# A change to a kernel

A Trainium2 kernel in raw Bass. Each change is traced through the code before it is run; then its result is given, and at the end why.

## The inputs

From the reference program:

~~~python
kernel_name = 'mk_adj_resnorm_d4_adj_128_c7d676'
~~~

The reference program's inputs, by name, type and shape:

~~~text
x: float32 [2708, 128]
adj: float32 [2708, 2708]
L0_gnn_W: float32 [128, 128]
L0_gnn_a: float32 [256, 1]
L1_gnn_W: float32 [128, 128]
L1_gnn_b: float32 [128]
L2_gnn_W: float32 [128, 128]
L2_gnn_a: float32 [64]
L3_gnn_msg_w: float32 [128, 256]
L3_gnn_msg_b: float32 [128]
L3_gnn_upd_w: float32 [128, 256]
L3_gnn_upd_b: float32 [128]
L3_gnn_ln_w: float32 [128]
L3_gnn_ln_b: float32 [128]
~~~

## The kernel

This version passes the check below. Parts that the changes do not touch are left out, as marked.

~~~python
from contextlib import ExitStack
import concourse.bass as bass
from concourse import mybir
F32 = mybir.dt.float32
BF16 = mybir.dt.bfloat16
I32 = mybir.dt.int32
U32 = mybir.dt.uint32
ALU = mybir.AluOpType
ACT = mybir.ActivationFunctionType
AX = mybir.AxisListType
P = 128
D = 128
HEADS, HD = 4, 32
SLOPE = 0.2
EPS = 1e-5
NEG_INF = 9.0e15
BANK = 512
NB = 22
SEGS = 8
SEG = 340
W2 = D + HEADS
RING = 8
ROWS = 2
EARLY = 4
FIRST = 5
AHEAD = 15
LATE = 14
TAIL = 7
TAIL1 = 6
TOP = 7
CAP = 4
EDGE = 2 * 64 + 65
LISTED = EDGE + 128
EW = LISTED + 128
GROUPS2 = [(0, 4), (4, 4), (8, 4), (12, 4), (16, 3), (19, 2), (21, 1)]
QUEUE3 = 6
MSLOTS = 10
SUMS = 7 - CAP
LEAD3 = 3
PAIRS = 11
PAIR, SECOND = 246, 120
OWN = (SECOND, PAIR - SECOND)
KM, KO = 14, 24
O1, O2, O3 = 2 * D + 1, D + HEADS, 3 * D
W3 = D
def wait_apart(eng, always, waits):
    waits = [(s, v if isinstance(v, int) else eng.to_reg(v)) for s, v in waits if not (isinstance(v, int) and v == 0)]
    eng.wait_ge(always, 1)
    for s, v in waits:
        eng.wait_ge(s, v)
class Steps:
    def __init__(self, eng, sem, per_call=0, always=None):
        self.eng, self.sem, self.per_call, self.always = eng, sem, per_call, always
        self.base, self.count = 0, 0
    def call(self, n):
        assert self.count in (0, self.per_call), self.count
        self.base, self.count = n * self.per_call, 0
    def done(self, instruction, apart=False):
        instruction.then_inc(self.sem, 1)
        self.count += 1
        if apart:
            wait_apart(self.eng, self.always, [(self.sem, self.base + self.count)])
        else:
            self.eng.wait_ge(self.sem, self.base + self.count)
def build(nc, x, xT, adj, adjT, w0, w0T, a0, w1T, b1, w2, w2T, a2, wsT, wdT, msg_b, u1T, u2T, upd_b, ln_w, ln_b, out):
    N = x.shape[0]
    LAST = N - P * (NB - 1)
    assert N == PAIR * (PAIRS - 1) + SECOND + P and 0 < LAST < P and SEGS * SEG >= N > (SEGS - 1) * SEG
    def dram(name, shape):
        return nc.dram_tensor(name, shape, F32).ap()
    near0 = dram("near0", (N, D))
    own1 = dram("own1", (N, O1))
    near2, near2f = dram("near2", (N, W2)), dram("near2f", (N, D))
    own2 = dram("own2", (N, O2))
    near3 = dram("near3", (N, W3))
    own3 = dram("own3", (N, O3))
    epem = [dram(f"e{c}", (N, 1)) for c in range(2)]
    sj = [dram(f"sj{c}", (N, 1)) for c in range(HEADS)]
    ctx = ExitStack()
    with ctx:
        def sb(name, shape, dt=F32, life=ctx):
            return life.enter_context(nc.sbuf_tensor(name, shape, dt))
        def sem(name):
            return ctx.enter_context(nc.semaphore(name))
        def flat(buffer, at, n, w):
            return buffer[:, :, :].rearrange("p a b -> p (a b)")[:, at:at + n * w].rearrange("p (n w) -> p n w", w=w)
        def rn(n):
            return P if n < NB - 1 else LAST
        chunks = [(c, min(BANK, N - c)) for c in range(0, N, BANK)]
        CH = len(chunks)
# ... lines 91 to 95 left out
        others, before = sb("others", [P, P]), sb("before", [P, P])
        owned = sb("owned", [P, NB])
        iota = sb("iota", [P, CAP * P])
        places = sb("places", [P, SEGS * 8])
        offs = sb("offs", [P, SEGS * 8])
        ecol = sb("ecol", [P, CAP])
# ... lines 102 to 115 left out
        T8, diag = sb("T8", [P, NB, 8]), sb("diag", [P, NB])
        IX = sb("IX", [P, NB, TOP], I32)
        posf = sb("posf", [P, NB, TOP])
# ... lines 119 to 147 left out
        accT = sb("accT", [P, 2, BANK], life=life)
        tt = sb("tt", [P, 2, 4, D], life=life)
        xcT = sb("xcT", [P, 2, BANK], life=life)
# ... lines 151 to 154 left out
        look = sb("look", [P, TOP, SEGS * 8], life=life)
        found = sb("found", [P, TOP], life=life)
# ... lines 157 to 167 left out
        G3 = sb("G3", [P, QUEUE3, TOP + 1, D], life=life)
        Go = sb("Go", [P, 2, CAP, D], life=life)
        agg = sb("agg", [P, 2, D], life=life)
        msgo, aggS = sb("msgo", [P, 2, CAP, D], life=life), sb("aggS", [P, 2, 2 * P], life=life)
        hh, xb = sb("hh", [P, 2, D], life=life), sb("xb", [P, 2, D], life=life)
        t3, yo = sb("t3", [P, 2, D], life=life), sb("yo", [P, 2, 2, D], life=life)
        A = sb("A", [P, CAP, 2 * P], life=life)
        E2 = sb("E2", [P, NB, EW], life=life)
        more = sb("more", [P, 2, NB, SEGS * 8], life=life)
        M = sb("M", [P, MSLOTS, CAP * P], life=life)
        Mh = sb("Mh", [P, 2, CAP * P], life=life)
        listed = sb("listed", [P, CAP, EDGE], life=life)
        ownL = sb("ownL", [P, 2, CAP, D], life=life)
        entry, erow = sb("entry", [P, 11, CAP, 2], life=life), sb("erow", [P, 11, CAP], life=life)
        IO = sb("IO", [P, 11, CAP], I32, life=life)
        life.close()
        life = ExitStack()
        g_xT = sb("g_xT", [P, N], life=life)
        u1_b = sb("u1_b", [P, N], life=life)
        junk = sb("junk", [P, N], life=life)
        grows = sb("grows", [P, 4, N], life=life)
        cols = sb("cols", [P, 2, N], life=life)
        G = sb("G", [P, KO, W2], life=life)
        prodg = sb("prodg", [P, KO, D], life=life)
        zero = sb("zero", [1, P + BANK], life=life)
        a0g = sb("a0g", [P, 2], life=life)
        wag, wa1 = sb("wag", [P, 2, P], life=life), sb("wa1", [P, 2], life=life)
        xo = sb("xo", [P, D], life=life)
        Z, rz, gnmx = sb("Z", [P, HEADS], life=life), sb("rz", [P, HEADS], life=life), sb("gnmx", [P, HEADS], life=life)
        zz, ez, ge = sb("zz", [P, 4], life=life), sb("ez", [P, 2], life=life), sb("ge", [P, 2], life=life)
        dpos, dsum = sb("dpos", [P, 1], life=life), sb("dsum", [P, 1], life=life)
        t, t2 = sb("t", [P, D], life=life), sb("t2", [P, D], life=life)
        gst6, gmv, gstd, grstd = (sb("gst6", [P, 6], life=life), sb("gmv", [P, 2], life=life), sb("gstd", [P, 2], life=life),
                                  sb("grstd", [P, 1], life=life))
        xTb, hwm, o1 = sb("xTb", [P, P], life=life), sb("hwm", [P, D], life=life), sb("o1", [P, O1], life=life)
        in2, in3 = sb("in2", [P, O2], life=life), sb("in3", [P, O3], life=life)
        n3t, o3, yt = sb("n3t", [P, W3], life=life), sb("o3", [P, O3], life=life), sb("yt", [P, D], life=life)
        st6g, mvg = sb("st6g", [P, PAIRS, 6], life=life), sb("mvg", [P, NB, 2], life=life)
        stdg, rstdg = sb("stdg", [P, NB], life=life), sb("rstdg", [P, NB], life=life)
        tg, x2T = sb("tg", [P, PAIRS, D], life=life), sb("x2T", [P, PAIRS, D], life=life)
        life.close()
        GP = PAIRS
        own1_all = flat(grows, 0, NB, O1)
        n2t = flat(grows, NB * O1, NB, W2)
        o2t = flat(cols, 0, NB, O2)
        ps = ctx.enter_context(nc.psum_tensor("ps", [P, 8 * BANK], F32))
        def bank(b, at=0, width=BANK):
            return ps[:, b * BANK + at:b * BANK + at + width]
        acc = ps[:, 6 * BANK:6 * BANK + D]
        trn = ps[:, 6 * BANK + D:6 * BANK + 2 * D]
        prj = ps[:, 7 * BANK:8 * BANK]
        list_bank = ps[:, (8 - CAP) * BANK:8 * BANK].rearrange("p (k e) -> p k e", e=BANK)
        threes = [(q, min(3, GP - q)) for q in range(0, GP, 3)]
        def yps(g):
            return ps[:, 3 * g * BANK:3 * g * BANK + GP * D].rearrange("p (q d) -> p q d", d=D)
        def p2ps(c, m):
            at, w = (6 + c % 2) * BANK, D + 2 * HEADS
            return ps[:, at:at + m * w].rearrange("p (q w) -> p q w", w=w)
        s_const = sem("s_const")
        s_near = sem("s_near")
        s_w, s_x, s_w2, s_diag, s_xl = sem("s_w"), sem("s_x"), sem("s_w2"), sem("s_diag"), sem("s_xl")
        s_ring = [sem(f"s_ring{b}") for b in range(RING)]
        s_rows = [sem(f"s_rows{b}") for b in range(ROWS)]
        s_later = [sem(f"s_later{b}") for b in range(ROWS)]
        s_n2, s_n3, s_out = sem("s_n2"), sem("s_n3"), [sem("s_out_a"), sem("s_out_b")]
        s_g = [sem(f"s_g{b}") for b in range(8)]
        s_go = [sem("s_go_a"), sem("s_go_b")]
        k_set = sem("k_set")
        (p_wa, p_hw, p_e, p_ecol, p_gm, p_w2a) = (sem("p_wa"), sem("p_hw"), sem("p_e"), sem("p_ecol"),
                                                              sem("p_gm"), sem("p_w2a"))
        p_l0, p_z, p_sum, p_hw1, p_l1 = sem("p_l0"), sem("p_z"), sem("p_sum"), sem("p_hw1"), sem("p_l1")
        p_tail, p_t, p_xT, p_pr = sem("p_tail"), sem("p_t"), sem("p_xT"), sem("p_pr")
        p_rank, p_list, p_d = sem("p_rank"), sem("p_list"), sem("p_d")
        p_agg, p_opre, p_sums, p_nf = sem("p_agg"), sem("p_opre"), sem("p_sums"), sem("p_nf")
        c_hw, c_sg, c_w, c_hws, c_zs = sem("c_hw"), sem("c_sg"), sem("c_w"), sem("c_hws"), sem("c_zs")
        c_acc, c_std, c_x, c_xT, c_hw1, c_pr = sem("c_acc"), sem("c_std"), sem("c_x"), sem("c_xT"), sem("c_hw1"), sem("c_pr")
        c_neg, c_dinv, c_d = sem("c_neg"), sem("c_dinv"), sem("c_d")
        c_msg, c_msgo, c_aggS, c_h = sem("c_msg"), sem("c_msgo"), sem("c_aggS"), sem("c_h")
        v_few, v_set, v_wa, v_u3, v_w2a, v_e, v_w3 = (sem("v_few"), sem("v_set"), sem("v_wa"), sem("v_u3"), sem("v_w2a"),
                                                      sem("v_e"), sem("v_w3"))
        v_max, v_row, v_pos, v_rs, v_mv, v_nm = sem("v_max"), sem("v_row"), sem("v_pos"), sem("v_rs"), sem("v_mv"), sem("v_nm")
        v_rank, v_M, v_list, v_A, v_win, v_x3 = sem("v_rank"), sem("v_M"), sem("v_list"), sem("v_A"), sem("v_win"), sem("v_x3")
        v_h, v_out, v_s, v_pre, v_agg, v_opre = sem("v_h"), sem("v_out"), sem("v_s"), sem("v_pre"), sem("v_agg"), sem("v_opre")
        o_look, o_ix, o_g = sem("o_look"), sem("o_ix"), sem("o_g")
        s_bad, s_flag = sem("s_bad"), sem("s_flag")
        s_o1a, s_p2c, s_st2, s_st2o, s_yc, s_mvg, s_sg = (sem("s_o1a"), sem("s_p2c"), sem("s_st2"), sem("s_st2o"), sem("s_yc"),
                                                          sem("s_mvg"), sem("s_sg"))
        s_x2T, s_x2, s_x2c, s_p2, s_yT, s_c1 = sem("s_x2T"), sem("s_x2"), sem("s_x2c"), sem("s_p2"), sem("s_yT"), sem("s_c1")
        g_w, g_wa, g_was, g_wac, g_u, g_uc = sem("g_w"), sem("g_wa"), sem("g_was"), sem("g_wac"), sem("g_u"), sem("g_uc")
        g_in = {l: sem(f"g_in_{l}") for l in (1, 0, 2, 3)}
        g_dve = {l: sem(f"g_dve_{l}") for l in (1, 0, 2, 3)}
        g_act = {l: sem(f"g_act_{l}") for l in (0, 2, 3)}
        g_pe = {l: sem(f"g_pe_{l}") for l in (0, 2, 3)}
        g_st = {l: sem(f"g_st_{l}") for l in (1, 0, 2, 3)}
        g_rows = {l: sem(f"g_rows_{l}") for l in (0, 2, 3)}
        g_prod = {l: sem(f"g_prod_{l}") for l in (0, 2, 3)}
        g_acc = {l: sem(f"g_acc_{l}") for l in (0, 2, 3)}
        g_sj, g_sum, g_gelu, g_last = sem("g_sj"), sem("g_sum"), sem("g_gelu"), sem("g_last")
        block = ctx.enter_context(nc.Block())
        def apart(eng, *waits):
            wait_apart(eng, s_const, waits)
        def rows_of(it, h):
            return it * PAIR + h * SECOND
        def layer1_io(sp, r):
            for h in range(2):
                sp.dma_start(own1_all[:, h::2, :],
                             bass.AP(own1.tensor, rows_of(0, h) * O1, [[O1, P], [PAIR * O1, PAIRS], [1, O1]])).then_inc(s_o1a, 16)
            for g in range(2):
                sp.wait_ge(s_p2c, 8 * r + 4 * g + 4)
                for t_, table, w, stored in ((n2t, near2, W2, s_st2), (o2t, own2, O2, s_st2o)):
                    for h in range(2):
                        n = g * GP + (g * GP + h) % 2
                        count = len(range(n, (g + 1) * GP, 2))
                        sp.dma_start(bass.AP(table.tensor, rows_of(n // 2, h) * w, [[w, OWN[h]], [PAIR * w, count], [1, w]]),
                                     t_[0:OWN[h], n:(g + 1) * GP:2, :]).then_inc(stored, 16)
                    if g:
                        sp.dma_start(table[N - P + OWN[1]:N, :], t_[OWN[1]:P, NB - 1, :]).then_inc(stored, 16)
            sp.wait_ge(s_st2, 16 * 5 * (r + 1))
            sp.wait_ge(s_st2o, 16 * 5 * (r + 1))
        def layer1_act(act, r):
            for at, m in chunks:
                act.activation(g_xT[:, at:at + m], ps[:, at:at + m], ACT.Copy).then_inc(s_yc, 1)
            for g in range(2):
# ... lines 291 to 296 left out
                act.activation(x2T[:, :, :], yps(g), ACT.Copy).then_inc(s_x2c, 1)
                for c, (q, m) in enumerate(threes):
# ... lines 299 to 301 left out
                    act.activation(n2t[:, n:n + m, :], src[:, :, 0:W2], ACT.Copy)
                    act.activation(o2t[:, n:n + m, D:O2], src[:, :, W2:W2 + HEADS], ACT.Copy).then_inc(s_p2c, 1)
# ... lines 304 to 323 left out
        def layer1_dve(dve, r):
            c1 = Steps(dve, s_c1)
            c1.base = r * 10
            for g in range(2):
# ... lines 328 to 333 left out
                c1.done(dve.tensor_tensor(tg[:, :, :], tg[:, :, :], own1_all[:, at, 2 * D:O1].broadcast_to([P, GP, D]), ALU.mult))
# ... lines 335 to 373 left out
        def general_sp(sp):
# ... lines 375 to 381 left out
            def first(n, it, h):
# ... lines 383 to 386 left out
            every_block(sp, first)
# ... lines 388 to 445 left out
        def general_act(act):
            for half, u_of in enumerate((u1_b[:, :], cols[:, 1, :])):
                for c, (at, m) in enumerate(chunks):
                    act.wait_ge(g_u, CH * half + c + 1)
                    act.activation(u_of[:, at:at + m], ps[:, at:at + m], ACT.Copy).then_inc(g_uc, 1)
            def layer0(n, it, h):
# ... lines 452 to 457 left out
                act.activation(xTb[:, :], trn, ACT.Copy).then_inc(g_act[0], 1)
# ... lines 459 to 461 left out
            def layer2(n, it, h):
# ... lines 463 to 469 left out
                act.activation(xTb[:, :], trn, ACT.Copy).then_inc(g_act[2], 1)
            every_block(act, layer2)
            def layer3(n, it, h):
# ... lines 473 to 477 left out
                act.activation(xTb[:, :], acc, ACT.Copy).then_inc(g_act[3], 1)
# ... lines 479 to 484 left out
        def general_pe(pe):
            pe.wait_ge(g_w, 48)
            mm(pe, ps[:, 0:2], w0T_s[:, :], a0g[:, :], True, True).then_inc(g_wa, 1)
            pe.wait_ge(g_wac, 2)
            for half in range(2):
                for c, (at, m) in enumerate(chunks):
                    if half:
                        pe.wait_ge(g_uc, c + 1)
                    mm(pe, ps[:, at:at + m], wag[:, half, :], g_xT[:, at:at + m], True, True).then_inc(g_u, 1)
            pe.wait_ge(g_uc, 2 * CH)
            for at, m in chunks:
                mm(pe, ps[:, at:at + m], zero[0:1, 0:P], zero[0:1, P:P + m], True, False)
# ... lines 497 to 505 left out
            def layer0(n, it, h):
# ... lines 507 to 513 left out
                for at, m in chunks:
                    last = mm(pe, ps[:, at:at + m], hwm[:, :], cols[:, 0, at:at + m], False, False)
# ... lines 516 to 532 left out
        def general_dve(dve):
            dve.wait_ge(g_wa, 1)
            dve.memset(zero[:, :], 0.0).then_inc(g_was, 1)
            dve.tensor_copy(wa1[:, :], ps[:, 0:2]).then_inc(g_was, 1)
# ... lines 537 to 541 left out
            def first(n, it, h):
# ... lines 543 to 555 left out
            every_block(dve, first)
# ... lines 557 to 567 left out
            def layer0(n, it, h):
# ... lines 569 to 584 left out
                turns(n, 0, lambda m, at, K: dve.tensor_tensor(
                    prodg[:, 0:K, :], G[:, 0:K, 0:D], grows[:, 3, bass.ds(at, K)].unsqueeze(2).broadcast_to([P, K, D]), ALU.mult))
# ... lines 587 to 604 left out
            def layer2(n, it, h):
# ... lines 606 to 618 left out
                turns(n, 2, lambda m, at, K: dve.tensor_tensor(
                    prodg[:, 0:K, :].rearrange("p k (c d) -> p k c d", c=HEADS),
                    G[:, 0:K, 0:D].rearrange("p k (c d) -> p k c d", c=HEADS),
                    grows[:, :, bass.ds(at, K)].rearrange("p c k -> p k c").unsqueeze(3).broadcast_to([P, K, HEADS, HD]), ALU.mult))
                d2.done(dve.tensor_tensor(t[:, :].rearrange("p (c d) -> p c d", c=HEADS), acc.rearrange("p (c d) -> p c d", c=HEADS),
                                          rz[:, 0:HEADS].unsqueeze(2).broadcast_to([P, HEADS, HD]), ALU.mult))
# ... lines 625 to 635 left out
            def layer3(n, it, h):
# ... lines 637 to 639 left out
                def message(m, at, K):
                    dve.tensor_tensor(prodg[:, 0:K, :], G[:, 0:K, 0:D], mine[:, D:2 * D].unsqueeze(1).broadcast_to([P, K, D]),
                                      ALU.add).then_inc(g_sum, 1)
                    dve.wait_ge(g_gelu, m + 1)
                    return dve.tensor_tensor(prodg[:, 0:K, :], prodg[:, 0:K, :],
                                             grows[:, 0, bass.ds(at, K)].unsqueeze(2).broadcast_to([P, K, D]), ALU.mult)
# ... lines 646 to 687 left out
        past2 = [16 * count for first, count in GROUPS2] + [0]
        @block.sync
        def _(sp):
# ... lines 691 to 728 left out
            for g, (first, count) in enumerate(GROUPS2):
                sp.wait_ge(c_d, g + 1)
                if first < NB - 1:
                    sp.dma_start(bass.AP(near3.tensor, first * P * D, [[D, P], [P * D, count], [1, D]]),
                                 pd3[:, first:first + count, 0:D]).then_inc(s_n3, 16)
# ... lines 734 to 744 left out
        def _(pool):
# ... lines 746 to 749 left out
            pool.iota(iota[:, :], pattern=[[1, CAP * P]], base=0, channel_multiplier=0,
# ... lines 751 to 755 left out
            pool.iota(ecol[:, :], pattern=[[P, CAP]], base=1, channel_multiplier=1,
# ... lines 757 to 769 left out
            pool.affine_select(out=before[:, :], in_=before[:, :], compare_op=ALU.is_gt, fill=0.0, base=0,
                               pattern=[[1, P]], channel_multiplier=-1).then_inc(k_set, 1)
            for h, blocks in ((0, owned[:, 0:NB:2]), (1, owned[:, 1:NB - 1:2])):
                pool.affine_select(out=blocks, in_=blocks, compare_op=ALU.is_gt, fill=0.0, base=OWN[h],
                                   pattern=[[0, PAIRS - h]], channel_multiplier=-1).then_inc(k_set, 1)
            def all_begun(so_far):
                if so_far:
                    pool.wait_ge(o_g, so_far)
            def gather(dst, table, index, signal):
                pool.indirect_dma_start(out=dst, out_offset=None, in_=table,
                                        in_offset=bass.IndirectOffsetOnAxis(ap=index, axis=0), engine_sem=o_g).then_inc(signal, 16)
            for dst, src in [(w2c[:, 0:D], w2), (w2T_s, w2T), (w1T_s[:, :], w1T), (w3c[:, 0:D], wdT),
                             (w3c[:, D:2 * D], wsT), (w3c[:, 2 * D:3 * D], u1T), (u2T_s[:, :], u2T),
                             (b1_b[:, :], b1.partition_broadcast(P)), (b3_b[:, 0:D], msg_b.partition_broadcast(P)),
                             (b3_b[:, D:2 * D], upd_b.partition_broadcast(P)),
                             (lnw_b[:, :], ln_w.partition_broadcast(P)), (lnb_b[:, :], ln_b.partition_broadcast(P))]:
                pool.dma_start(dst, src).then_inc(s_w2, 16)
            for c in range(2):
                for g in range(HEADS):
                    pool.dma_start(a2_s[HD * g:HD * g + HD, HEADS * c + g:HEADS * c + g + 1],
                                   a2[HD * c:HD * c + HD].rearrange("(d a) -> d a", a=1)).then_inc(s_w2, 16)
            pool.memset(found[:, :], 0.0)
            for n in range(NB):
                r = rn(n)
                if n + ROWS < EARLY:
                    pool.wait_ge(v_pos, n + 1)
                elif n + ROWS < NB:
                    pool.wait_ge(v_row, n + 1)
                    pool.dma_start(rows[0:rn(n + ROWS), n % ROWS, :],
                                   adj[(n + ROWS) * P:(n + ROWS) * P + rn(n + ROWS), :]).then_inc(s_later[n % ROWS], 16)
                    pool.wait_ge(v_pos, n + 1)
                else:
                    pool.wait_ge(v_pos, n + 1)
                lk = Steps(pool, o_look)
                lk.base = n * 9
                lk.done(pool.tensor_tensor(look[0:r, :, :], places[0:r, :].unsqueeze(1).broadcast_to([r, TOP, SEGS * 8]),
                                           posf[0:r, n, :].unsqueeze(2).broadcast_to([r, TOP, SEGS * 8]), ALU.subtract))
                lk.done(pool.tensor_scalar(look[0:r, :, :], look[0:r, :, :], 0.0, None, ALU.is_equal))
                lk.done(pool.tensor_tensor(look[0:r, :, :], look[0:r, :, :],
                                           edges[0:r, n, 0:SEGS * 8].unsqueeze(1).broadcast_to([r, TOP, SEGS * 8]), ALU.mult))
                for width in (32, 16, 8, 4, 2):
                    lk.done(pool.tensor_tensor(look[0:r, :, 0:width], look[0:r, :, 0:width], look[0:r, :, width:2 * width], ALU.add))
                lk.done(pool.tensor_tensor(found[0:r, :], look[0:r, :, 0], look[0:r, :, 1], ALU.add))
                pool.tensor_copy(IX[0:r, n, :], found[0:r, :]).then_inc(o_ix, 1)
            pool.wait_ge(s_n2, 16 * (CH + 1))
            for g, (first, count) in enumerate(GROUPS2):
                pool.wait_ge(v_win, 1)
                all_begun(first)
                for n in range(first, first + count):
                    gather(G2[0:rn(n), n, :], near2f[:, :], WIX[0:rn(n), n:n + 1], s_g[g])
            pool.wait_ge(s_n3, 16 * len(GROUPS2))
            for g in range(NG3):
                pool.wait_ge(v_list, g + 1)
                if g:
                    pool.wait_ge(v_opre, g)
                all_begun(NB + (2 * TOP + CAP) * g)
                for k in range(CAP):
                    gather(Go[:, g % 2, k, :], near3[:, :], IO[:, g, k:k + 1], s_go[g % 2])
                for n in (2 * g, 2 * g + 1):
                    if n < LEAD3:
                        pool.wait_ge(c_d, len(GROUPS2))
                    else:
                        pool.wait_ge(v_agg, n - LEAD3 + 1)
                    all_begun(NB + (2 * TOP + CAP) * g + CAP + TOP * (n % 2))
                    for k in range(TOP):
                        gather(G3[0:rn(n), n % QUEUE3, k, :], near3[:, :], IX[0:rn(n), n, k:k + 1], s_g[n % QUEUE3])
        @block.scalar
        def _(act):
            act.wait_ge(v_set, 1)
            for g in range(8):
                act.wait_ge(p_hw, g + 1)
                n = 3 * g
                m, r = (3, P) if g < 7 else (1, LAST)
                act.activation(hwu[0:r, n:n + m, 0:D + 1], bank(6 + g % 2, 0, m * (D + 1))[0:r, :].rearrange("p (q w) -> p q w", w=D + 1),
                               ACT.Copy).then_inc(c_hw, 1)
            for j in range(NB):
                act.wait_ge(s_ring[j % RING], in_first(j))
                if j >= 2:
                    act.wait_ge(p_e, j - 1)
                act.activation(binT[0:rn(j), j % 2, :], ring[0:rn(j), j % RING, :], ACT.Sign).then_inc(c_sg, 1)
            act.dma_start(diag[:, 0:NB - 1], bass.AP(adj.tensor, 0, [[N + 1, P], [P * (N + 1), NB - 1], [1, 1]]),
                          allow_slow_non_contiguous=True).then_inc(s_diag, 16)
            act.dma_start(diag[0:LAST, NB - 1:NB], bass.AP(adj.tensor, P * (NB - 1) * (N + 1), [[N + 1, LAST], [1, 1]]),
                          allow_slow_non_contiguous=True).then_inc(s_diag, 16)
            act.wait_ge(v_e, 4)
            act.activation(wts[:, 0, :], ee[:, 0, :], ACT.Exp, bias=nmx0[:, 0:1]).then_inc(c_w, 1)
            act.wait_ge(c_w, 1)
            act.wait_ge(s_near, 32)
            def scale_hw(p):
                j = NB - 1 - p
                act.activation(hwu[0:rn(j), j, 0:D], hwu[0:rn(j), j, 0:D], ACT.Copy, scale=wts[0:rn(j), 0, j:j + 1]).then_inc(c_hws, 1)
            def sign0(p):
                j = NB - 1 - p
                act.wait_ge(s_ring[j % RING], in_layer0(j))
                if p >= 2:
                    act.wait_ge(p_z, p - 1)
                act.activation(binT[0:rn(j), p % 2, :], ring[0:rn(j), j % RING, :], ACT.Sign).then_inc(c_sg, 1)
            scale_hw(0)
            scale_hw(1)
            for p in range(NB):
                if p + 2 < NB:
                    scale_hw(p + 2)
                sign0(p)
            def acc_copy(past, c, func):
                at, m = chunks[c]
                act.wait_ge(p_tail, past + c + 1)
                if c >= 2:
                    act.wait_ge(p_t, past + c - 1)
                act.activation(accT[:, c % 2, 0:m], ps[:, at:at + m], func).then_inc(c_acc, 1)
            def deviations(past, c):
# ... lines 880 to 888 left out
            def transposed_copy(past, c, free, per_chunk):
# ... lines 890 to 893 left out
                act.activation(xcT[:, c % 2, 0:m], bank(c, 0, m), ACT.Copy).then_inc(c_xT, 1)
            def projected1(c):
                act.wait_ge(p_hw1, c + 1)
                act.wait_ge(v_rs, 2)
                for q, n in enumerate(blocks_of(c)):
                    scale = dinv[0:rn(n), 1, n:n + 1] if n < AHEAD else 1.0
                    last = act.activation(hw1[0:rn(n), n, :], bank(c, q * D, D)[0:rn(n), :], ACT.Copy, scale=scale)
                last.then_inc(c_hw1, 1)
            def scaled_late():
# ... lines 903 to 906 left out
                for n in range(AHEAD, NB):
                    last = act.activation(hw1[0:rn(n), n, :], hw1[0:rn(n), n, :], ACT.Copy, scale=dinv[0:rn(n), 1, n:n + 1])
                last.then_inc(c_hw1, 1)
            for s in range(SLOTS):
                if s == 0:
                    act.wait_ge(p_z, NB)
                    act.activation(zsb[:, 0, :], bank(6), ACT.Copy).then_inc(c_zs, 1)
                    act.activation(zsb[0:32, 1, :], bank(7)[0:32, :], ACT.Copy).then_inc(c_zs, 1)
                    act.activation(zsb[32:64, 1, 0:chunks[5][1]], bank(7, 0, chunks[5][1])[32:64, :], ACT.Copy).then_inc(c_zs, 1)
# ... lines 916 to 924 left out
                if s < CH:
                    acc_copy(0, s, ACT.Copy)
# ... lines 927 to 934 left out
            def projected2(c):
# ... lines 936 to 938 left out
                last = act.activation(hwu[:, full[0]:full[-1] + 1, 0:D],
                                      bank(6 + c % 2, 0, len(full) * D).rearrange("p (q w) -> p q w", w=D), ACT.Copy)
                if NB - 1 in b:
                    last = act.activation(hwu[0:LAST, NB - 1, 0:D], bank(6 + c % 2, len(full) * D, D)[0:LAST, :], ACT.Copy)
# ... lines 943 to 945 left out
                    deviations(CH, s - 2)
                    normal(CH, s - 2)
                if 0 <= s - 3 < CH:
                    transposed_copy(CH, s - 3, p_pr, 1)
                if 0 <= s - 4 < CH:
                    projected2(s - 4)
                if s < CH:
                    acc_copy(CH, s, ACT.Relu)
            def deviations2(g):
                first, count = GROUPS2[g]
                b = slice(first, first + count)
                act.wait_ge(v_mv, 2 * CH + g + 1)
                act.activation(std[:, b], mv[:, b, 1], ACT.Sqrt, bias=eps[:, 0:1]).then_inc(c_std, 1)
            deviations2(0)
            for g, (first, count) in enumerate(GROUPS2):
                b, r = slice(first, first + count), rn(first)
                act.wait_ge(p_xT, 2 * CH + g + 1)
                m = sum(rn(n) for n in range(first, first + count))
                act.activation(x3T[:, :, :].rearrange("p n d -> p (n d)")[:, first * P:first * P + m], bank(2 + g % 2, 0, m),
                               ACT.Copy).then_inc(c_xT, 1)
                if g + 1 < len(GROUPS2):
                    deviations2(g + 1)
                act.wait_ge(p_d, g + 1)
                act.activation(pd3[0:r, b, 0:D], bank(g % 2, 0, count * D)[0:r, :].rearrange("p (q w) -> p q w", w=D),
                               ACT.Copy).then_inc(c_d, 1)
            def messages(n):
                act.wait_ge(v_pre, n + 1)
                at = G3[0:rn(n), n % QUEUE3, :, :]
                act.activation(at, at, ACT.Gelu).then_inc(c_msg, 1)
            def messages_listed(g):
                act.wait_ge(v_opre, g + 1)
                act.activation(msgo[:, g % 2, :, :], msgo[:, g % 2, :, :], ACT.Gelu).then_inc(c_msgo, 1)
            def aggregated(g):
                act.wait_ge(p_agg, 2 * g + 2)
                if g >= 2:
                    act.wait_ge(p_nf, g - 1)
                act.activation(aggS[:, g % 2, 0:P + rn(2 * g + 1)], bank(SUMS, 0, P + rn(2 * g + 1)), ACT.Copy).then_inc(c_aggS, 1)
            def features(g):
                act.wait_ge(p_nf, g + 1)
                if g:
                    act.wait_ge(v_h, g)
                act.activation(hh[:, :, :], bank(g % 3).rearrange("p (b w) -> p b w", w=2 * D)[:, :, D:2 * D], ACT.Gelu).then_inc(c_h, 1)
            def deviations3(g, first=0, last=2):
                for k in range(first, last):
                    act.wait_ge(v_mv, 2 * CH + len(GROUPS2) + 2 * g + k + 1)
                    act.activation(std[:, 2 * g:2 * g + 2], mv[:, 2 * g:2 * g + 2, 1], ACT.Sqrt, bias=eps[:, 0:1]).then_inc(c_std, 1)
            for g in range(NG3):
                messages_listed(g)
                messages(2 * g)
                if 0 < g < NG3 - 1:
                    deviations3(g - 1)
                messages(2 * g + 1)
                aggregated(g)
                if g == NG3 - 1:
                    deviations3(g - 1, 0, 1)
                features(g)
            deviations3(NG3 - 2, 1, 2)
            deviations3(NG3 - 1)
            act.wait_ge(s_out[0], 32 * (NG3 - NG3 // 2))
            act.wait_ge(s_out[1], 32 * (NG3 // 2))
            general_if_needed(act, general_act)
        @block.tensor
        def _(pe):
            pe.wait_ge(s_w, 16 * 3)
            mm(pe, bank(6, 0, 1), w0T_s[:, :], a0_s[:, :], True, True).then_inc(p_wa, 1)
            pe.wait_ge(v_wa, 1)
            pe.wait_ge(s_x, 16)
            for g in range(8):
                if g >= 2:
                    pe.wait_ge(c_hw, g - 1)
                for q, n in enumerate(range(3 * g, min(3 * g + 3, NB))):
                    last = mm(pe, bank(6 + g % 2, q * (D + 1), D + 1)[0:rn(n), :], xT_s[:, own_columns(n)], w0a[:, :], True, True)
                last.then_inc(p_hw, 1)
            pe.wait_ge(v_set, 1)
            zeros = w3[:, 0:4, :].rearrange("p n w -> p (n w)")
            mm(pe, bank(0, 0, 4 * NB), zeros, zeros[:, 0:4 * NB], True, False)
            pe.wait_ge(v_u3, 1)
            for j in range(NB):
                pe.wait_ge(c_sg, j + 1)
                for i in range(NB):
                    last = mm(pe, bank(0, 4 * i, 4)[0:rn(i), :], binT[0:rn(j), j % 2, i * P:i * P + rn(i)], u3[0:rn(j), j, :], False, j == NB - 1)
                last.then_inc(p_e if j < NB - 1 else p_ecol, 1)
                if j == 8:
                    pe.wait_ge(s_w2, 16 * 20)
                    mm(pe, bank(7, 0, 2 * HEADS), w2T_s, a2_s[:, :], True, True).then_inc(p_w2a, 1)
                    pe.wait_ge(v_w2a, 2)
                    mm(pe, bank(7, 8, 1), ones[:, :], wa_sum[:, :], True, True).then_inc(p_w2a, 1)
            pe.wait_ge(k_set, 16)
            pe.wait_ge(v_e, 1)
            mm(pe, bank(7, 0, P)[0:2, :], emx[:, :], ident[:, :], True, True).then_inc(p_gm, 1)
            pe.wait_ge(v_e, 3)
            mm(pe, bank(7, P, 2), ones[0:2, :], gm[0:2, 0:2], True, True).then_inc(p_gm, 1)
            def share0(j, c):
                at, m = chunks[c]
                return mm(pe, ps[:, at:at + m], hwu[0:rn(j), j, 0:D], ring[0:rn(j), j % RING, at:at + m], j == NB - 1, j == 0)
# ... lines 1041 to 1084 left out
            def share1(j, c):
                at, m = chunks[c]
                last = mm(pe, ps[:, at:at + m], hw1[0:rn(j), j, :], ring[0:rn(j), j % RING, at:at + m], j == 0, False)
                if j // 4 == c:
                    last = mm(pe, ps[:, j * P:j * P + rn(j)], hw1[0:rn(j), j, :], ident[0:rn(j), 0:rn(j)], False, j == NB - 1)
# ... lines 1090 to 1155 left out
            def lists(g):
# ... lines 1157 to 1159 left out
                w = LISTED if g else EDGE
                for k in range(CAP):
# ... lines 1162 to 1165 left out
            for g, (first, count) in enumerate(GROUPS2):
# ... lines 1167 to 1172 left out
                for q, n in enumerate(range(first, first + count)):
# ... lines 1174 to 1178 left out
                for q, n in enumerate(range(first, first + count)):
                    last = mm(pe, bank(g % 2, q * D, D)[0:rn(n), :], x3T[:, n, 0:rn(n)], w3c[:, 0:D], True, True)
                last.then_inc(p_d, 1)
            for q in range(CH):
                if q >= 2:
                    pe.wait_ge(v_s, q - 1)
# ... lines 1185 to 1197 left out
            def own_shares_listed():
                for k in range(CAP):
                    for n in range(2):
                        last = mm(pe, bank(3, k * D, D), M[:, n, k * P:(k + 1) * P], E2[:, n, EDGE:LISTED], n == 0, n == 1)
                last.then_inc(p_opre, 1)
            def aggregate_listed(g):
# ... lines 1204 to 1208 left out
                for k in range(CAP):
# ... lines 1210 to 1222 left out
            pe.wait_ge(v_s, CH)
# ... lines 1224 to 1243 left out
        def _(dve):
# ... lines 1245 to 1249 left out
            dve.memset(T8[:, :, :], 0.0)
# ... lines 1251 to 1267 left out
            dve.memset(T8[:, NB - 1, 0:1], 1.0).then_inc(v_set, 1)
# ... lines 1269 to 1294 left out
            def extract_rest(n):
# ... lines 1296 to 1298 left out
                few.done(dve.max(T8[0:r, n, :], V))
# ... lines 1300 to 1302 left out
                few.done(dve.max_index(places8, T8[0:r, n, :], V))
                few.done(dve.memset(T8[0:r, n, TOP:8], -1.0))
                dve.match_replace(edges[0:r, n, SEGS * 8:2 * SEGS * 8], T8[0:r, n, :], V, 0.0)
                dve.tensor_tensor(edges[0:r, n, 0:SEGS * 8], I64[0:r, n % 2, :], offs[0:r, :], ALU.add)
                dve.tensor_copy(posf[0:r, n, :], places8[:, 0:TOP]).then_inc(v_pos, 1)
            def extract(first, last):
                for piece in range(first, last):
# ... lines 1310 to 1408 left out
            few.done(dve.tensor_tensor_scan(more[:, 1, :, :].rearrange("p n k -> p (n k)"),
                                           ones[:, 0:1].broadcast_to([P, NB * SEGS * 8]),
# ... lines 1411 to 1416 left out
            few.done(dve.tensor_copy(T8[:, :, TOP], diag[:, :]))
            few.done(dve.tensor_copy(wf[:, 0, :], IX[:, :, 0]))
            dve.tensor_tensor(wf[:, 1, :], diag[:, :], T8[:, :, 0], ALU.is_ge)
# ... lines 1420 to 1435 left out
            few.done(dve.tensor_tensor(more[:, 1, :, :], more[:, 1, :, :], badv[:, 3, :].unsqueeze(2).broadcast_to([P, NB, SEGS * 8]), ALU.add))
            few.done(dve.tensor_tensor(E2[:, :, 2 * SEGS * 8:3 * SEGS * 8], more[:, 1, :, :], more[:, 0, :, :], ALU.mult))
            def normal2(g, first, count):
                r, b = rn(first), slice(first, first + count)
# ... lines 1440 to 1444 left out
                for q in range(count):
                    last = dve.bn_aggr(mv[0:r, first + q, :], st6[0:r, q, :])
# ... lines 1447 to 1449 left out
                for q in range(count):
                    n = first + q
# ... lines 1452 to 1460 left out
            def take_list(g):
                dve.wait_ge(p_list, g + 1)
                w = SEGS * 8
                here, chosen = Mh[:, 0, 0:CAP * w].rearrange("p (k w) -> p k w", w=w), Mh[:, 1, :].rearrange("p (k i w) -> p k i w", i=2, w=w)
                few.done(dve.tensor_copy(listed[:, :, :], list_bank[:, :, 0:EDGE]))
                if g:
                    dve.tensor_copy(ownL[:, g % 2, :, :], list_bank[:, :, EDGE:LISTED])
                few.done(dve.tensor_tensor(here, listed[:, :, 2 * w:3 * w], ecol[:, :].unsqueeze(2).broadcast_to([P, CAP, w]), ALU.is_equal))
                few.done(dve.tensor_tensor(chosen, listed[:, :, 0:2 * w].rearrange("p k (i w) -> p k i w", w=w),
                                           here.unsqueeze(2).broadcast_to([P, CAP, 2, w]), ALU.mult))
# ... lines 1471 to 1473 left out
            def list_to_rows(g):
                if g:
                    dve.wait_ge(p_sums, g)
                for k in range(CAP):
# ... lines 1478 to 1482 left out
            for g, (first, count) in enumerate(GROUPS2):
                normal2(g, first, count)
            def normal3(g, signal_at):
# ... lines 1486 to 1492 left out
                if signal_at == 0:
                    dve.tensor_tensor(xb[:, :, :], X[:, b, :], lnb_b[:, :].unsqueeze(1).broadcast_to([P, 2, D]), ALU.add)
                dve.wait_ge(c_std, 2 * CH + len(GROUPS2) + 2 * g + signal_at + 1)
                few.done(dve.reciprocal(rstd[:, b], std[:, b]))
            def update(g):
# ... lines 1498 to 1506 left out
                few.done(dve.tensor_tensor(t3[:, :, :], t3[:, :, :], lnw_b[:, :].unsqueeze(1).broadcast_to([P, 2, D]), ALU.mult))
# ... lines 1508 to 1515 left out
            def checks():
                dve.wait_ge(c_neg, NB)
                few.done(dve.tensor_reduce(bads[:, :], negs[:, :], AX.X, ALU.add))
                few.done(dve.tensor_scalar(bad[:, 0:1], bads[:, :], 0.0, None, ALU.is_gt))
                few.done(dve.tensor_reduce(bads[:, :], gsum[:, :], AX.X, ALU.add))
                few.done(dve.tensor_scalar(bad[:, 1:2], bads[:, :], 60.0, None, ALU.is_gt))
                few.done(dve.tensor_tensor(badv[:, 0, :], T8[:, :, 0], diag[:, :], ALU.max))
                few.done(dve.tensor_tensor(badv[:, 1, :], T8[:, :, 0], diag[:, :], ALU.min))
                few.done(dve.tensor_tensor(badv[:, 1, :], badv[:, 1, :], T8[:, :, 1], ALU.max))
                few.done(dve.tensor_tensor(badv[:, 0, :], badv[:, 0, :], badv[:, 1, :], ALU.subtract))
                few.done(dve.tensor_reduce(bads[:, :], badv[:, 0, :], AX.X, ALU.min))
                few.done(dve.tensor_tensor(bad[:, 2:3], bads[:, :], thr[:, :], ALU.is_le))
                few.done(dve.scalar_tensor_tensor(out=badv[:, 1, :], in0=diag[:, :], scalar=0.0, in1=cnt[:, :], op0=ALU.is_gt, op1=ALU.add))
                few.done(dve.tensor_tensor(badv[:, 2, :], badv[:, 1, :], zd[:, :, 1], ALU.not_equal))
                few.done(dve.tensor_reduce(bad[:, 3:4], badv[:, 2, :], AX.X, ALU.max))
                few.done(dve.tensor_tensor(badv[:, 3, 0:NG3], rank[:, 5, 0:NB:2], rank[:, 5, 1:NB:2], ALU.add))
                few.done(dve.tensor_reduce(bads[:, :], badv[:, 3, 0:NG3], AX.X, ALU.max))
                few.done(dve.tensor_scalar(bad[:, 4:5], bads[:, :], float(CAP * P), None, ALU.is_gt))
                dve.tensor_reduce(bads[:, :], bad[:, :], AX.X, ALU.add).then_inc(s_bad, 1)
            def own_parts(q):
                b = blocks_of(q)
                dve.wait_ge(p_pr, CH + q + 1)
                at = (4 + q % 2 * 2) * BANK
                for first, m, r in [(b[0], 4, P)] if q < CH - 1 else [(b[0], 1, P), (b[1], 1, LAST)]:
                    n, to = slice(first, first + m), at + (first - b[0]) * 2 * D
                    last = dve.tensor_tensor(E2[0:r, n, EDGE:EW], ps[0:r, to:to + m * 2 * D].rearrange("p (q w) -> p q w", w=2 * D),
                                             b3_b[0:r, :].unsqueeze(1).broadcast_to([r, m, 2 * D]), ALU.add)
                last.then_inc(v_s, 1)
            def listed_before_gelu(g):
                dve.wait_ge(s_go[g % 2], 16 * CAP * (g // 2 + 1))
                if g >= 2:
                    dve.wait_ge(p_sums, g - 1)
                if g:
                    own = ownL[:, g % 2, :, :]
                else:
                    dve.wait_ge(p_opre, 1)
                    own = bank(3, 0, CAP * D).rearrange("p (k d) -> p k d", d=D)
                dve.tensor_tensor(msgo[:, g % 2, :, :], Go[:, g % 2, :, :], own, ALU.add).then_inc(v_opre, 1)
            def before_gelu(n):
                r, q = rn(n), n % QUEUE3
                own = bank(n // 2 % 3, n % 2 * 2 * D, D)[0:r, :]
                dve.wait_ge(p_pr, 2 * CH + n // 2 + 1)
                dve.tensor_tensor(G3[0:r, q, TOP, :], pd3[0:r, n, 0:D], own, ALU.add)
                dve.wait_ge(s_g[q], past2[q] + 16 * TOP * (n // QUEUE3 + 1))
                dve.tensor_tensor(G3[0:r, q, 0:TOP, :], G3[0:r, q, 0:TOP, :], own.unsqueeze(1).broadcast_to([r, TOP, D]),
                                  ALU.add).then_inc(v_pre, 1)
            def aggregate(n):
                r, at = rn(n), G3[0:rn(n), n % QUEUE3, :, :]
                dve.wait_ge(c_msg, n + 1)
                few.done(dve.tensor_tensor(at, at, T8[0:r, n, :].unsqueeze(2).broadcast_to([r, TOP + 1, D]), ALU.mult))
                if n >= 2:
                    dve.wait_ge(p_agg, n - 1)
                dve.tensor_reduce(agg[0:r, n % 2, :], at.rearrange("p k d -> p d k"), AX.X, ALU.add).then_inc(v_agg, 1)
            for q in range(CH):
                own_parts(q)
            dve.wait_ge(c_d, len(GROUPS2))
            rows_to_list(1)
            rows_to_list(2)
            list_to_rows(0)
            take_list(1)
            for g in range(NG3):
                listed_before_gelu(g)
                before_gelu(2 * g)
                if g + 3 < NG3:
                    rows_to_list(g + 3)
                aggregate(2 * g)
                if 0 < g < NG3 - 1:
                    update(g - 1)
                before_gelu(2 * g + 1)
                if g + 1 < NG3:
                    list_to_rows(g + 1)
                aggregate(2 * g + 1)
                if g + 2 < NG3:
                    take_list(g + 2)
                if g == 1:
                    checks()
            update(NG3 - 2)
            dve.wait_ge(v_out, NG3 - 1)
            update(NG3 - 1)
            dve.wait_ge(s_bad, 2)
            few.done(dve.tensor_scalar(bads[:, :], prj[:, 0:1], 0.5, None, ALU.is_gt))
            dve.tensor_copy(flag[:, :], bads[:, :]).then_inc(s_flag, 1)
            dve.wait_ge(s_out[0], 32 * (NG3 - NG3 // 2))
            dve.wait_ge(s_out[1], 32 * (NG3 // 2))
            general_if_needed(dve, general_dve)
def kernel(**inputs):
    import numpy as _np
    import concourse.bacc as _bacc
    from concourse import mybir as _mybir
    from concourse.bass_utils import run_bass_kernel_spmd as _run
    a = {k: _np.asarray(v) for k, v in inputs.items()}
    D = a["x"].shape[1]
    laid = {
        "x": a["x"], "xT": a["x"].T, "adj": a["adj"], "adjT": a["adj"].T,
        "w0": a["L0_gnn_W"], "w0T": a["L0_gnn_W"].T, "a0": a["L0_gnn_a"],
        "w1T": a["L1_gnn_W"].T, "b1": a["L1_gnn_b"],
        "w2": a["L2_gnn_W"], "w2T": a["L2_gnn_W"].T, "a2": a["L2_gnn_a"],
# ... lines 1613 to 1626 left out
~~~

## The check

Each version is built for the chip and then run in the instruction-level simulator with its race detector on. The run must end, and the outputs must be finite and agree with the reference within bounds. A version can fail by a data race, a semaphore race, a deadlock, NaN or inf, wrong values, a read of memory that it has not written, or a refusal by the build. The simulator fills memory that was never written with NaN and refuses most reads of bytes that still belong to an earlier tile.

## Change 1, to the kernel above

~~~diff
--- before.py
+++ after.py
@@ -37,6 +37,7 @@
 MSLOTS = 10
 SUMS = 7 - CAP
 LEAD3 = 3
+SLOT_AT = LISTED + 9
 PAIRS = 11
 PAIR, SECOND = 246, 120
 OWN = (SECOND, PAIR - SECOND)
@@ -216,6 +217,7 @@
         acc = ps[:, 6 * BANK:6 * BANK + D]
         trn = ps[:, 6 * BANK + D:6 * BANK + 2 * D]
         prj = ps[:, 7 * BANK:8 * BANK]
+        slot_weights = ps[:, (8 - CAP) * BANK + SLOT_AT:(8 - CAP) * BANK + SLOT_AT + NB * 8].rearrange("p (n k) -> p n k", k=8)
         list_bank = ps[:, (8 - CAP) * BANK:8 * BANK].rearrange("p (k e) -> p k e", e=BANK)
         threes = [(q, min(3, GP - q)) for q in range(0, GP, 3)]
         def yps(g):
@@ -242,6 +244,7 @@
         c_hw, c_sg, c_w, c_hws, c_zs = sem("c_hw"), sem("c_sg"), sem("c_w"), sem("c_hws"), sem("c_zs")
         c_acc, c_std, c_x, c_xT, c_hw1, c_pr = sem("c_acc"), sem("c_std"), sem("c_x"), sem("c_xT"), sem("c_hw1"), sem("c_pr")
         c_neg, c_dinv, c_d = sem("c_neg"), sem("c_dinv"), sem("c_d")
+        c_slots = sem("c_slots")
         c_msg, c_msgo, c_aggS, c_h = sem("c_msg"), sem("c_msgo"), sem("c_aggS"), sem("c_h")
         v_few, v_set, v_wa, v_u3, v_w2a, v_e, v_w3 = (sem("v_few"), sem("v_set"), sem("v_wa"), sem("v_u3"), sem("v_w2a"),
                                                       sem("v_e"), sem("v_w3"))
@@ -989,6 +992,8 @@
                 for k in range(first, last):
                     act.wait_ge(v_mv, 2 * CH + len(GROUPS2) + 2 * g + k + 1)
                     act.activation(std[:, 2 * g:2 * g + 2], mv[:, 2 * g:2 * g + 2, 1], ACT.Sqrt, bias=eps[:, 0:1]).then_inc(c_std, 1)
+            act.wait_ge(v_s, CH)
+            act.activation(slot_weights, T8[:, :, :], ACT.Copy).then_inc(c_slots, 1)
             for g in range(NG3):
                 messages_listed(g)
                 messages(2 * g)
@@ -1562,7 +1567,9 @@
             def aggregate(n):
                 r, at = rn(n), G3[0:rn(n), n % QUEUE3, :, :]
                 dve.wait_ge(c_msg, n + 1)
-                few.done(dve.tensor_tensor(at, at, T8[0:r, n, :].unsqueeze(2).broadcast_to([r, TOP + 1, D]), ALU.mult))
+                if n == 0:
+                    dve.wait_ge(c_slots, 1)
+                few.done(dve.tensor_tensor(at, at, slot_weights[0:r, n, :].unsqueeze(2).broadcast_to([r, TOP + 1, D]), ALU.mult))
                 if n >= 2:
                     dve.wait_ge(p_agg, n - 1)
                 dve.tensor_reduce(agg[0:r, n % 2, :], at.rearrange("p k d -> p d k"), AX.X, ALU.add).then_inc(v_agg, 1)
~~~

### Trace

1. Hunks in order.
- `SLOT_AT = LISTED + 9`: EDGE = 2*64+65 = 193, LISTED = 321, so SLOT_AT = 330.
- `slot_weights`: a PSUM view of 22*8 = 176 fp32 from bank 8-CAP = 4, column 330.
- `c_slots`: one new semaphore.
- ACT: waits `v_s` >= CH, then copies all of `T8` into `slot_weights`, before the layer-3 loop.
- DVE `aggregate(n)`: waits `c_slots` once at n = 0, and multiplies G3 by `slot_weights` instead of `T8`.

2. Extent. Columns 330 to 505 lie inside 512, so the view stays in bank 4. Per partition the view is 704 bytes and adds no SBUF. Shapes: `T8` is [P, 22, 8] and the view [P, 22, 8]; `slot_weights[0:r, n, :]` broadcasts to [r, 8, D], matching `at`, since TOP+1 = 8.

3. Operand legality. ACT may write fp32 to PSUM. The DVE multiply now has one PSUM tensor and one SBUF tensor, and the Trainium skill's PSUM page allows at most one PSUM tensor input. Both are fp32, and the copy keeps the values.

4. Is the source complete? `dve.memset(T8[:, :, :], 0.0)` covers all partitions. The top values and the diagonal column follow, the latter under `few.done(dve.tensor_copy(T8[:, :, TOP], diag[:, :]))`. These precede `own_parts` on DVE, whose `v_s` increments ACT awaits. The printed lines show no later T8 write.

5. Could old bank 4 contents be in use at the copy? `own_parts(q)` reads banks 4 and 5 for even q, 6 and 7 for odd q, except that the last, q = 5 with two blocks, reads bank 6 alone. All CH reads are complete at `v_s` = CH, so the projection data is dead.

6. Do later matmuls overwrite columns 330 to 505? `lists(g)` uses w = EDGE = 193 or LISTED = 321 columns of each bank in `list_bank`, ending below 330. A first matmul there clears written bits across the bank but not data. The bytes survive, so wrong values do not follow from this reuse.

7. Deadlock? ACT reaches the wait after every group's `c_d`, so DVE's `dve.wait_ge(c_d, len(GROUPS2))` is already served. `own_parts` needs `p_pr` and no layer-3 ACT work. ACT increments `c_slots` before `messages_listed(0)`; DVE asks for it only in `aggregate(0)`. No cycle appears. A single increment meets the threshold 1, so the semaphore is clean.

8. Is bank 4 free of other engines during the ACT write? PE has `pe.wait_ge(v_s, CH)`, the same event that releases ACT. `take_list(1)` waits `p_list` >= 2 before the g loop, so PE must run `lists(1)` into banks 4 to 7 in this period. Its input comes from `rows_to_list(1)`, a DVE step that does not wait for `c_slots`. The printed DVE path reaches `c_slots` only in `aggregate(0)`, after `take_list(1)`. The diff gives PE no `c_slots` wait. PE's write and ACT's write meet in one bank with no order between them, though at disjoint columns.

9. Does disjointness of columns save it? The skill's PSUM page says a collision is by bank and quadrant, whatever the address, and that the hardware does not arbitrate. Both accesses cover all four quadrants. Columns do not help.

10. DVE reads, g = 0. `take_list(1)` has emptied the list bank and `rows_to_list(2)` has been issued; then come `aggregate(0)` and `aggregate(1)`, both reading bank 4, then `take_list(2)`. `lists(2)` must write bank 4 between `take_list(1)` and `take_list(2)`. A safe order would need it after the multiply of `aggregate(1)`. PE's body at 1224 to 1243 and the waits in `lists` are left out, so this order is undecided. A middle trip, g = 5, has the same shape: `lists(7)` against multiplies 10 and 11. At g = 9 and 10 there is no `take_list(g + 2)`, so list traffic ends; the last `prj` result sits in bank 7.

11. The old multiply read T8 from SBUF, so PE's writes to `list_bank` had only `take_list` to respect. The change makes bank 4 live throughout the loop without altering any PE wait.

12. Weighing: space, shapes, values and progress hold. The strongest fault is bank 4 shared between ACT's `slot_weights` write and PE's `lists(1)`, followed by DVE's multiplies against later `lists`. Actual overlap of the first pair depends on timing; the second covers twenty-odd reads. Hidden PE waits could keep them apart. The forecast is a PSUM bank conflict reported as a data race.

Verdict before the run: it fails with a data race (chance of passing: 34 in 100).

### Result

The version failed with a data race.

~~~text
PsumBankConflict: PSUM bank conflict (core 0): PE WRITE(ps) and the earlier Activation WRITE(ps) both use PSUM bank 4, partitions 0-31, and nothing orders them: the earlier instruction is Activation instruction #242 and engine PE is only synchronized with Activation instructions through #241.
Prior Instruction I-2532 : ACT Activation wait:S[v_s]>=6 out=[dt.float32@ps_set+2378:[[4096, 128], [1, 176]]] in=[dt.float32@T8_set:[[176, 128], [1, 176]], 0, 1, 0] func=ActivationFunctionType.Copy  update:S[c_slots]++1
Current Instruction I-4370 :  PE Matmult wait:S[v_list]>=1 out=[dt.float32@ps_set+2048:[[4096, 128], [1, 321]]] in=[dt.float32@E2_set+898:[[9878, 128], [1, 321]], dt.float32@M_set+1024:[[5120, 128], [1, 128]]] start_tensor_calc=True stop_tensor_calc=False tile_size=(128, 128) tile_position=(0, 0) 
~~~

## Why change 1 failed

Another version passed the same check. Against the failing version (the hunks that bear on the fault; 3 others are left out):

~~~diff
--- before.py
+++ after.py
@@ -37,7 +37,6 @@
 MSLOTS = 10
 SUMS = 7 - CAP
 LEAD3 = 3
-SLOT_AT = LISTED + 9
 PAIRS = 11
 PAIR, SECOND = 246, 120
 OWN = (SECOND, PAIR - SECOND)
@@ -217,7 +216,6 @@
         acc = ps[:, 6 * BANK:6 * BANK + D]
         trn = ps[:, 6 * BANK + D:6 * BANK + 2 * D]
         prj = ps[:, 7 * BANK:8 * BANK]
-        slot_weights = ps[:, (8 - CAP) * BANK + SLOT_AT:(8 - CAP) * BANK + SLOT_AT + NB * 8].rearrange("p (n k) -> p n k", k=8)
         list_bank = ps[:, (8 - CAP) * BANK:8 * BANK].rearrange("p (k e) -> p k e", e=BANK)
         threes = [(q, min(3, GP - q)) for q in range(0, GP, 3)]
         def yps(g):
@@ -244,7 +242,6 @@
         c_hw, c_sg, c_w, c_hws, c_zs = sem("c_hw"), sem("c_sg"), sem("c_w"), sem("c_hws"), sem("c_zs")
         c_acc, c_std, c_x, c_xT, c_hw1, c_pr = sem("c_acc"), sem("c_std"), sem("c_x"), sem("c_xT"), sem("c_hw1"), sem("c_pr")
         c_neg, c_dinv, c_d = sem("c_neg"), sem("c_dinv"), sem("c_d")
-        c_slots = sem("c_slots")
         c_msg, c_msgo, c_aggS, c_h = sem("c_msg"), sem("c_msgo"), sem("c_aggS"), sem("c_h")
         v_few, v_set, v_wa, v_u3, v_w2a, v_e, v_w3 = (sem("v_few"), sem("v_set"), sem("v_wa"), sem("v_u3"), sem("v_w2a"),
                                                       sem("v_e"), sem("v_w3"))
@@ -992,8 +986,6 @@
                 for k in range(first, last):
                     act.wait_ge(v_mv, 2 * CH + len(GROUPS2) + 2 * g + k + 1)
                     act.activation(std[:, 2 * g:2 * g + 2], mv[:, 2 * g:2 * g + 2, 1], ACT.Sqrt, bias=eps[:, 0:1]).then_inc(c_std, 1)
-            act.wait_ge(v_s, CH)
-            act.activation(slot_weights, T8[:, :, :], ACT.Copy).then_inc(c_slots, 1)
             for g in range(NG3):
                 messages_listed(g)
                 messages(2 * g)
@@ -1567,9 +1559,7 @@
             def aggregate(n):
                 r, at = rn(n), G3[0:rn(n), n % QUEUE3, :, :]
                 dve.wait_ge(c_msg, n + 1)
-                if n == 0:
-                    dve.wait_ge(c_slots, 1)
-                few.done(dve.tensor_tensor(at, at, slot_weights[0:r, n, :].unsqueeze(2).broadcast_to([r, TOP + 1, D]), ALU.mult))
+                few.done(dve.tensor_tensor(at, at, T8[0:r, n, :].unsqueeze(2).broadcast_to([r, TOP + 1, D]), ALU.mult))
                 if n >= 2:
                     dve.wait_ge(p_agg, n - 1)
                 dve.tensor_reduce(agg[0:r, n % 2, :], at.rearrange("p k d -> p d k"), AX.X, ALU.add).then_inc(v_agg, 1)
~~~

The added `act.activation(slot_weights, T8[:, :, :], ACT.Copy)` writes PSUM bank 4, columns 330 to 505; the message's offset 2378 is 2048 + 330. It waits only for `v_s` >= 6.

The other instruction is the first bank-4 matmul of `lists(1)`. Its output starts at 2048 and is 321 columns wide, which is `LISTED`, and it waits for `v_list` >= 1. That wait belongs to DVE's list work. DVE asks for `c_slots` only in `aggregate(0)`, after `take_list(1)` has already required this PE output. So nothing carries ACT's #242 to PE, which is synchronized only through #241.

The deciding rule is stated by the message and by the Trainium skill's PSUM page: two engines conflict by bank and quadrant, so disjoint columns do not help.

The repair removes the PSUM view, the ACT copy and its semaphore, and `aggregate` reads `T8` in SBUF again. That cures this pair, because the extra access to bank 4 no longer exists.

A chip could be harmed too. The skill gives no hardware arbitration: overlapping accesses raise `PSUM_COLLISION`, and a colliding ScalarE write is mostly dropped, which would spoil the weights. Whether the two overlap in time was not run.

The trace in hindsight. Step 8 decided it: no `c_slots` reaches PE before `lists(1)`. Step 9 supplied the bank rule. The message confirms bank 4, columns from 330 and the 321-column matmul, which step 6 had taken partly from left-out lines.

Step 10's "A safe order would need it after the multiply of `aggregate(1)`" is too narrow: `lists(2)` finished and ordered before `aggregate(0)` would also be safe.

Step 11's "had only `take_list` to respect" is false: `own_parts` reads banks 4 to 7 and `prj[:, 0:1]` reads bank 7.

Step 12's "the second covers twenty-odd reads" overcounts. There are 22 multiplies, but the last list, `lists(10)`, must be complete before `take_list(10)` at g = 8, so the four multiplies with n = 18 to 21 cannot have a later `lists` after them, as step 10's remark on g = 9 and 10 implies.

The second suspicion, DVE multiplies against later `lists`, rests on left-out PE lines and stays unsettled. The passing version lacks it, since its multiply reads `T8`.

To carry over. When spare columns of a PSUM bank are given to a new engine, find each later access to that bank by other engines and the wait that orders it behind the new write. A wait added only in a later consumer does not order a write by the bank's other writer that the consumer has already required before that wait.
